# A change to a kernel

A Trainium2 kernel in raw Bass. Each change is traced through the code before it is run; then its result is given, and at the end why.

## The inputs

From the reference program:

~~~python
kernel_name = 'mk_vit_tower_cls_d1_tok_img2048_r4_b93541'
~~~

The reference program's inputs, by name, type and shape:

~~~text
x: float32 [64, 64, 64, 2]
cls_tok: float32 [1, 1, 512]
L0_tok_A: float32 [64, 64, 64, 2]
L0_tok_B: float32 [64, 64, 2]
L0_tok_log_dt: float32 [64, 1]
L0_attn_Wq: float32 [512, 512]
L0_attn_bq: float32 [512]
L0_attn_Wk: float32 [512, 512]
L0_attn_bk: float32 [512]
L0_attn_Wv: float32 [512, 512]
L0_attn_bv: float32 [512]
L0_attn_Wo: float32 [512, 512]
L0_attn_bo: float32 [512]
L0_ffn_Wg: float32 [8, 512]
L0_ffn_W1: float32 [1792, 512]
L0_ffn_W2: float32 [512, 1792]
L0_ffn_W3: float32 [1792, 512]
L0_ffn_A1: float32 [8, 32, 512]
L0_ffn_B1: float32 [8, 1792, 32]
L0_ffn_A2: float32 [8, 32, 1792]
L0_ffn_B2: float32 [8, 512, 32]
L0_ffn_A3: float32 [8, 32, 512]
L0_ffn_B3: float32 [8, 1792, 32]
~~~

## The kernel

This version passes the check below. Parts that the changes do not touch are left out, as marked.

~~~python
from contextlib import ExitStack
import concourse.bass as bass
from concourse import mybir
F32 = mybir.dt.float32
F16 = mybir.dt.float16
BF16 = mybir.dt.bfloat16
ACT = mybir.ActivationFunctionType
ALU = mybir.AluOpType
AX = mybir.AxisListType
P = 128
W_SCALE = 64.0
W_UNSCALE = 1.0 / W_SCALE
def tokenizer_phase(nc, arena, attn_w, attn_pair, spectra, kry_b, readout, log_dt, cls_rows, consts, tokens):
# ... lines 14 to 23 left out
    with ExitStack() as ctx:
        def sb(name, shape, dt):
            return ctx.enter_context(nc.sbuf_tensor(name, shape, dt))
        def sem(name):
            return ctx.enter_context(nc.semaphore(name))
# ... lines 29 to 55 left out
        ps = ctx.enter_context(nc.psum_tensor("ps_tok", [P, 8, 512], F32))
# ... lines 57 to 66 left out
        s_norm = sem("a_norms")
# ... lines 68 to 88 left out
        def bank(g, n):
            return ps[:, 2 * g + n, :]
        def bank4(g, n, m=P):
            return ps[:, 2 * g + n, 0:CH * m].rearrange("p (h m) -> p h m", m=m)
        def pairs(g, lo, hi):
            return ps[:, 2 * g:2 * g + 2, :].rearrange("p b (h m) -> p b h m", h=2)[:, :, :, lo:hi]
# ... lines 95 to 122 left out
        with nc.Block() as block:
            @block.sync
            def _(sp):
                for dst, src in ((eye32, eye32_d), (eye16, eye16_d), (two_eye, two_eye_d),
                                 (half_eye, half_eye_d), (ones16, ones16_d), (ones32, ones32_d)):
                    sp.dma_start(dst[:], src).then_inc(s_const, 16)
# ... lines 129 to 150 left out
            def _(act):
                def copy(out, src, scale):
                    return nc.scalar.activation(out, src, ACT.Copy, scale=scale)
                act.wait_ge(s_dt, 32)
                nc.scalar.activation(half_dt[:], half_dt[:], ACT.Exp).then_inc(s_dt, 1)
                def one_set(i, first):
# ... lines 157 to 159 left out
                    for s, (kind, k) in enumerate(rounds):
                        for g in (0, 2):
# ... lines 162 to 164 left out
                            for out, src, scale in copies(kind, k, g):
                                last = copy(out, src, scale)
# ... lines 167 to 177 left out
            def _(dve):
                def copy(out, src, scale):
                    if scale == 1.0:
                        return nc.vector.tensor_copy(out, src)
                    return nc.vector.tensor_scalar(out, src, scale, None, ALU.mult)
                dve.wait_ge(s_const, 16 * 6)
                dve.wait_ge(s_dt, 33)
                nc.vector.tensor_scalar(half_dt[:], half_dt[:], 0.5, None, ALU.mult).then_inc(s_dve, 1)
                dve.wait_ge(s_dve, 1)
                nc.vector.tensor_tensor(drive[:], drive[:], half_dt[:], ALU.mult).then_inc(s_dve, 1)
                dve.wait_ge(s_dve, 2)
                LINKS = 5
                def one_set(i, first):
                    count = [0]
                    def link(ins):
                        count[0] += 1
                        ins.then_inc(s_dve, 1)
                        dve.wait_ge(s_dve, i * LINKS + (count[0] + 2))
                    dve.wait_ge(s_raw, (i + 1) * 16)
                    dt_set = half_dt[:, bass.ds(i * SET, SET)]
                    nc.vector.tensor_tensor(minus_back[:], raw[:], dt_set.unsqueeze(2).broadcast_to([P, SET, P]),
                                            ALU.mult).then_inc(s_rawfree, 1)
                    dve.wait_ge(s_rawfree, i + 1)
                    link(nc.vector.tensor_scalar(minus_back[64:P, :, 0:64], minus_back[64:P, :, 0:64], -1.0, None,
                                                 ALU.mult))
                    nc.vector.tensor_tensor(minus_back[:], minus_back[:],
                                            eye32[:].unsqueeze(1).broadcast_to([P, SET, P]),
                                            ALU.subtract).then_inc(s_back, 1)
                    dve.wait_ge(s_back, i + 1)
                    nc.vector.tensor_reduce(row_sum[:], minus_back[:], AX.X, ALU.add,
                                            apply_absolute_value=True).then_inc(s_norm, 1)
                    dve.wait_ge(s_read, (i + 1) * 16)
                    nc.vector.tensor_scalar(read_t[64:P], read_t[64:P], -1.0, None, ALU.mult).then_inc(s_neg, 1)
                    dve.wait_ge(s_diag, 2 * i + 1)
                    nc.vector.tensor_reduce(col_max[:], ps[:, 0:8:2, :].rearrange("p b (h m) -> p b h m", m=P),
                                            AX.X, ALU.max)
                    link(nc.vector.tensor_reduce(row_max[:], ps[0:SET, 1, 0:P], AX.X, ALU.max))
                    nc.vector.tensor_scalar(row_diag[:], eye32[0:SET, 0:SET], row_max[:, 0:1], None,
                                            ALU.mult).then_inc(s_bcast, 1)
                    dve.wait_ge(s_diag, 2 * i + 2)
                    link(nc.vector.tensor_tensor(alpha[:], col_max[:], ps[:, 3, 0:SET], ALU.mult))
                    link(nc.vector.reciprocal(alpha[:], alpha[:]))
                    link(nc.vector.tensor_scalar(alpha[:], alpha[:], -1.0, None, ALU.mult))
                    nc.vector.tensor_tensor(inv16[:], minus_back[:],
                                            alpha[:].unsqueeze(2).broadcast_to([P, SET, P]),
                                            ALU.mult).then_inc(s_start, 1)
                    for s, (kind, k) in enumerate(rounds):
                        for g in (1, 3):
# ... lines 226 to 228 left out
                            for out, src, scale in copies(kind, k, g):
                                last = copy(out, src, scale)
                            last.then_inc(s_vec, 1)
                        if kind == "square" and k - 1 in SPLITS:
                            r = SPLITS.index(k - 1)
                            dve.wait_ge(s_ahi, i * 4 + (r + 1))
                            nc.vector.scalar_tensor_tensor(attn_lo[:, bass.ds(i, 1), r], attn_stage[:, r:r + 1],
                                                           W_SCALE, attn_hi[:, bass.ds(i, 1), r],
                                                           ALU.mult, ALU.subtract).then_inc(s_alo, 1)
                    assert count[0] == LINKS
# ... lines 239 to 242 left out
            def _(pe):
                mm = nc.tensor.matmul
                pe.wait_ge(s_const, 16 * 6)
                def one_set(i, first):
                    pe.wait_ge(s_abs, i + 1)
                    pe.wait_ge(s_norm, i + 1)
# ... lines 249 to 251 left out
                    for g in range(CHAINS):
                        mm(bank(g, 0), ones16[:], chain(corr16, g), start=True, stop=True)
                    nc.tensor.transpose(ps[0:SET, 1, 0:P], row_sum[:], eye32[:]).then_inc(s_diag, 1)
                    pe.wait_ge(s_bcast, i + 1)
                    mm(ps[:, 3, 0:SET], ones32[0:SET, :], row_diag[:], start=True, stop=True).then_inc(s_diag, 1)
                    pe.wait_ge(s_start, i + 1)
                    pe.wait_ge(s_neg, i + 1)
                    for s, (kind, k) in enumerate(rounds):
                        for g in range(CHAINS):
# ... lines 261 to 263 left out
                            if kind in ("corr16", "corr32"):
                                x, b = (inv16, minus_back16) if kind == "corr16" else (inv32, minus_back)
                                mm(bank(g, 0), eye16[:], two_eye[:], start=True, stop=False)
                                for j, h in enumerate(hs):
                                    last = mm(bank4(g, 0)[:, j], x[:, h], b[:, h], start=False, stop=j == CH - 1)
                            elif kind in ("inv16", "inv32"):
                                x, c = (inv16, corr16) if kind == "inv16" else (inv32, corr32)
                                final = kind == "inv32" and k == EXACT - 1
                                if final:
                                    mm(bank(g, 1), eye16[:], half_eye[:], start=True, stop=False)
                                for j, h in enumerate(hs):
                                    last = mm(bank4(g, 1)[:, j], c[:, h], x[:, h], start=not final, stop=not final or j == CH - 1)
# ... lines 276 to 278 left out
                            elif kind == "seed":
                                b = drive[:, bass.ds(i * SET + CH * g, CH)]
                                mm(bank(g, 1)[:, 0:CH], eye32[:], b, start=True, stop=False)
                                for j, h in enumerate(hs):
                                    last = mm(bank(g, 1)[:, j:j + 1], power_t[:, h],
                                              drive[:, bass.ds(i * SET + h, 1)], start=False, stop=j == CH - 1)
                            elif kind == "square":
                                n = 1 << k
                                for j, h in enumerate(hs):
                                    last = mm(pairs(g, 0, P + n)[:, j // 2, j % 2], power_t[:, h], wide[:, h, 0:P + n],
                                              start=True, stop=True)
                            elif kind == "last_double":
                                n = 1 << k
                                for j, h in enumerate(hs):
                                    last = mm(bank(g, j // 2)[:, (j % 2) * n:(j % 2 + 1) * n], power_t[:, h],
                                              krylov[:, h, 0:n], start=True, stop=True)
                            else:
                                for m in range(2):
                                    h = CH * g + 2 * k + m
                                    last = mm(bank(g, m)[0:CHANNELS], read_t[:, h], krylov[:, h, :], start=True,
                                              stop=True)
                            last.then_inc(s_pe, 1)
                one_set(0, True)
                with pe.Fori(1, SETS) as i:
                    one_set(i, False)
def attention_phase(nc, attn_pair, ffn_w, ffn_pair, biases, consts, tokens, mixed):
    eye32_d, eye_bf_d, causal_d, own_head_d = consts
    IMAGES, S, D = tokens.shape
    HEADS, DK = 16, 32
    QB = 4
    QUADS = IMAGES // QB
# ... lines 310 to 317 stand in the diff
            return ctx.enter_context(nc.sbuf_tensor(name, shape, dt))
        def sem(name):
            return ctx.enter_context(nc.semaphore(name))
        w_hi, w_lo = attn_pair
        f_hi, f_lo = ffn_pair
        PART = f_hi.shape[1] // QUADS
        stage = sb("b_stage", [P, PART], F32)
        bias = sb("bias", [P, 4, KT], F32)
        eye32 = sb("b_eye32", [P, P], F32)
        own_head = sb("own_head", [P, G], F32)
        eye_bf = sb("b_eye_bf", [S, S], BF16)
        causal = sb("causal", [S, KT * S], BF16)
        rows = sb("b_rows", [S, QB, D], F32)
        normed = sb("b_normed", [S, QB, D], F32)
        stats = sb("b_stats", [S, QB, 6], F32)
        mean = sb("b_mean", [S, QB], F32)
        gap = sb("b_gap", [S, QB], F32)
        spread = sb("b_spread", [S, QB], F32)
        var_eps = sb("b_var_eps", [S, QB], F32)
        rstd = sb("b_rstd", [S, QB], F32)
        minus_half = sb("b_minus_half", [S, QB], F32)
        x_hi = sb("b_x_hi", [P, 2, KT, T], F16)
        x_lo = sb("b_x_lo", [P, 2, KT, T], F16)
        q_t = sb("q_t", [P, 2, KT, T], F32)
# ... lines 342 to 351 stand in the diff
        c_lo = sb("c_lo", [P, KT, T], F16)
# ... lines 353 to 359 stand in the diff
        s_flo = sem("b_ffn_low")
        s_diag = sem("b_key_blocks")
        s_rows = sem("b_rows_loaded")
        s_resid = sem("b_resid_loaded")
        s_stored = sem("b_mixed_stored")
        s_stats = sem("b_stats")
        s_var = sem("b_variance")
        s_rstd = sem("b_rstd")
        s_normed = sem("b_normed")
# ... lines 369 to 374 stand in the diff
        s_exp = sem("b_exponentials")
        s_pt = sem("b_probs_turned")
        s_pt_act = sem("b_probs_t_act")
        s_pt_dve = sem("b_probs_t_dve")
        s_ctx = sem("b_contexts")
        s_norm = sem("b_contexts_normed")
        KINDS = {"xt": "AD", "ct": "AD", "q": "A", "k": "A", "v": "A", "vt": "D", "wo": "A", "ot": "D"}
        s_unit = {k: sem(f"b_{k}_products") for k in KINDS}
# ... lines 383 to 390 stand in the diff
                                                          ("q", 1, "ot", -1), ("k", 1, "xt", 2))):
            order = [x for j in range(4) for x in ((heavy, of, j), (light, light_of, j))]
            SLOTS[f"A{b}"] = order[0:5]
            SLOTS[f"B{b}"] = [order[5], order[6], order[7]]
        def units(name, q, prev, nxt, nxt2):
            here = {-1: prev, 1: nxt, 2: nxt2}
            return [(kind, q + of, j) for kind, of, j in SLOTS[name] if here[of]]
        START = [("xt", 0), ("v", 0), ("q", 0), ("vt", 0), ("k", 0), ("xt", 1)]
        FINISH = [("ct", QUADS - 1), ("wo", QUADS - 1), ("ot", QUADS - 1)]
        def whole(kinds):
            return [(kind, n, j) for kind, n in kinds for j in range(4)]
        def run_quads(eng, prologue, quad, epilogue):
            prologue()
            quad(0, 0, False, True, True)
            with eng.Fori(0, (QUADS - 4) // 2) as i:
                quad(i * 2 + 1, 1, True, True, True)
                quad(i * 2 + 2, 0, True, True, True)
            quad(QUADS - 3, 1, True, True, True)
# ... lines 409 to 411 left out
        with nc.Block() as block:
            @block.sync
            def _(sp):
# ... lines 415 to 425 left out
                def store(n):
                    sp.wait_ge(s_copy["ot", "D"], count(n, 3, 4))
# ... lines 428 to 430 left out
                def load_rows(n):
                    sp.wait_ge(s_normed, count(n - 1, 3, 4))
                    sp.dma_start(rows[:], tokens[bass.ds(n * QB, QB)].rearrange("b s d -> s b d")).then_inc(s_rows, 16)
                load_resid(0)
                load_rows(1)
                load_rows(2)
                load_part(1)
                with sp.Fori(0, QUADS - 3) as n:
                    load_rows(n + 3)
                    store(n)
                    sp.wait_ge(s_stored, n * 16 + 16)
                    load_resid(n + 1)
                    load_part(n + 2)
                for n in range(QUADS - 3, QUADS):
                    store(n)
                    sp.wait_ge(s_stored, n * 16 + 16)
                    if n + 1 < QUADS:
                        load_resid(n + 1)
                    if n + 2 < QUADS:
                        load_part(n + 2)
# ... lines 451 to 457 stand in the diff
                    pool.wait_ge(s_var, n + 1)
                    nc.gpsimd.tensor_tensor(rstd[:], var_eps[:], minus_half[:], ALU.pow).then_inc(s_rstd, 1)
                def quad(q, par, prev, nxt, nxt2):
                    pool.wait_ge(s_copy["k", "A"], count(q, 3, 4))
                    for b in range(QB):
                        if prev or b:
                            pool.wait_ge(s_scores, count(q, b - 1, QB))
                        keys = k_t[:, par, :, b * S:(b + 1) * S].unsqueeze(2).broadcast_to([P, KT, G, S])
                        mine = own_head[:].unsqueeze(1).unsqueeze(3).broadcast_to([P, KT, G, S])
                        nc.gpsimd.tensor_tensor(k_diag[:], keys, mine, ALU.mult).then_inc(s_diag, 1)
                        if nxt2 and b == 1:
                            root(q + 2)
                def prologue():
                    root(0)
                    root(1)
                run_quads(pool, prologue, quad, lambda: None)
            @block.scalar
# ... lines 475 to 481 stand in the diff
                    elif kind in ("q", "k", "v"):
                        b = bias[:, "qkv".index(kind), j:j + 1]
                        dst = v_t[:, j] if kind == "v" else (q_t if kind == "q" else k_t)[:, par, j]
                        ins = nc.scalar.activation(dst, src[:, 0:T], ACT.Identity, bias=b,
                                                   scale=W_UNSCALE)
                    else:
                        ins = nc.scalar.activation(o_t[:, j], src[:, 0:T], ACT.Identity, bias=bias[:, 3, j:j + 1],
                                                   scale=W_UNSCALE)
                    ins.then_inc(s_copy[kind, "A"], 1)
                def fill(which, par):
                    for kind, n, j in which:
                        if "A" in KINDS[kind]:
                            copy_unit(kind, n, 1 - par, j)
                def prologue():
                    act.wait_ge(s_const, 80)
                    fill(whole(START[:1]), 0)
                    fill(whole(START[1:]), 1)
                def quad(q, par, prev, nxt, nxt2):
                    for b in range(QB):
                        beside = units(f"A{b}", q, prev, nxt, nxt2)
                        fill(beside[:3], par)
                        act.wait_ge(s_shift, count(q, b, QB))
                        nc.scalar.activation(probs[:], probs[:], ACT.Exp, scale=DK ** -0.5).then_inc(s_exp, 1)
                        fill(beside[3:], par)
                        act.wait_ge(s_pt, count(q, b, QB))
                        nc.scalar.activation(probs_t[:, 0:2], ps[0:S, SCORES:SCORES + 2, 0:G * S]
                                             .rearrange("p t (g k) -> p t g k", g=G), ACT.Copy).then_inc(s_pt_act, 1)
                        fill(units(f"B{b}", q, prev, nxt, nxt2), par)
                        if b == 1:
                            act.wait_ge(s_part, q * 16 + 16)
                            nc.scalar.activation(f_hi[:, bass.ds(q * PART, PART)], stage[:], ACT.Copy,
                                                 scale=W_SCALE).then_inc(s_fhi, 1)
                run_quads(act, prologue, quad, lambda: fill(whole(FINISH), 0))
            @block.vector
# ... lines 516 to 522 stand in the diff
                        ins = nc.vector.tensor_tensor(lo[:, j], src[:, 0:T], hi[:, j], ALU.subtract)
                    elif kind == "vt":
                        ins = nc.vector.tensor_copy(v_rows[:, par, j, :, 0:DK],
                                                    src[0:S].rearrange("p (h d) -> p h d", d=DK))
                    else:
                        if j == 0:
                            dve.wait_ge(s_resid, n * 16 + 16)
                        ins = nc.vector.tensor_tensor(resid[:, j], src[0:S], resid[:, j], ALU.add)
                    ins.then_inc(s_copy[kind, "D"], 1)
                def fill(which, par):
                    for kind, n, j in which:
                        if "D" in KINDS[kind]:
                            copy_unit(kind, n, 1 - par, j)
                def ln_stats(n, bs):
                    if bs[0] == 0:
                        dve.wait_ge(s_rows, n * 16 + 16)
                    for b in bs:
                        nc.vector.bn_stats(stats[:, b], rows[:, b]).then_inc(s_stats, 1)
                    if bs[-1] < QB - 1:
                        return
                    dve.wait_ge(s_stats, count(n, 3, 4))
                    tt = nc.vector.tensor_tensor
                    tt(mean[:], stats[:, :, 1], stats[:, :, 4], ALU.add)
                    tt(gap[:], stats[:, :, 1], stats[:, :, 4], ALU.subtract)
                    tt(spread[:], stats[:, :, 2], stats[:, :, 5], ALU.add).then_inc(s_moments, 1)
                    dve.wait_ge(s_moments, n * 2 + 1)
                    nc.vector.tensor_scalar(mean[:], mean[:], 0.5, None, ALU.mult)
                    tt(gap[:], gap[:], gap[:], ALU.mult)
                    nc.vector.tensor_scalar(spread[:], spread[:], 1.0 / D, EPS, ALU.mult,
                                            ALU.add).then_inc(s_moments, 1)
                    dve.wait_ge(s_moments, n * 2 + 2)
                    nc.vector.scalar_tensor_tensor(var_eps[:], gap[:], 0.25, spread[:], ALU.mult,
                                                   ALU.add).then_inc(s_var, 1)
                def ln_rows(n, bs):
                    if bs[0] == 0:
                        dve.wait_ge(s_rstd, n + 1)
                    for b in bs:
# ... lines 560 to 566 stand in the diff
                        ln_rows(n, (0, 1, 2, 3))
                        if n == 0:
                            fill(whole(START[:1]), 0)
                    fill(whole(START[1:]), 1)
                def quad(q, par, prev, nxt, nxt2):
                    for b in range(QB):
                        dve.wait_ge(s_scores, count(q, b, QB))
                        scores = ps[0:S, SCORES:SCORES + KT, 0:G * S].rearrange("p t (g k) -> p t g k", g=G)
                        nc.vector.tensor_reduce(top[:], scores, AX.X, ALU.max).then_inc(s_top, 1)
                        dve.wait_ge(s_top, count(q, b, QB))
# ... lines 577 to 582 stand in the diff
                        fill(units(f"B{b}", q, prev, nxt, nxt2), par)
                        if nxt2 and b == 0:
                            ln_stats(q + 2, (0, 1))
                            ln_stats(q + 2, (2, 3))
                        if nxt2 and b in (1, 2):
                            ln_rows(q + 2, (2 * b - 2, 2 * b - 1))
                        if b == 1:
                            dve.wait_ge(s_fhi, q + 1)
# ... lines 591 to 618 stand in the diff
                        for b in range(QB):
                            last = nc.tensor.transpose(out[:, b * S:(b + 1) * S], normed[:, b, j * P:(j + 1) * P],
                                                       eye32[0:S, 0:S])
                    elif kind == "ct":
                        if j == 0:
                            pe.wait_ge(s_norm, count(n, 3, 4))
                        for b in range(QB):
                            flat = context[:, b].rearrange("p h d -> p (h d)")
                            last = nc.tensor.transpose(out[:, b * S:(b + 1) * S], flat[:, j * P:(j + 1) * P],
                                                       eye32[0:S, 0:S])
                    elif kind in ("q", "k", "v", "wo"):
                        m = ("q", "k", "v", "wo").index(kind)
                        hi, lo = (c_hi, c_lo) if kind == "wo" else (x_hi[:, 1 - par], x_lo[:, 1 - par])
                        src = "ct" if kind == "wo" else "xt"
                        if j == 0 and kind in ("v", "wo"):
                            pe.wait_ge(s_copy[src, "A"], count(n, 3, 4))
                            pe.wait_ge(s_copy[src, "D"], count(n, 3, 4))
                        for k in range(KT):
                            for i, (a, x) in enumerate(((w_hi, hi), (w_hi, lo), (w_lo, hi))):
                                last = mm(out[:, 0:T], a[:, m, k, j * P:(j + 1) * P], x[:, k],
                                          start=k == 0 and i == 0, stop=k == KT - 1 and i == 2)
                    elif kind == "vt":
                        if j == 0:
                            pe.wait_ge(s_copy["v", "A"], count(n, 3, 4))
                        for t in range(KT):
                            last = nc.tensor.transpose(out[0:S, t * P:(t + 1) * P], v_t[:, t, j * S:(j + 1) * S],
                                                       eye32[:])
                    else:
                        if j == 0:
                            pe.wait_ge(s_copy["wo", "A"], count(n, 3, 4))
                        for t in range(KT):
                            last = nc.tensor.transpose(out[0:S, t * P:(t + 1) * P], o_t[:, t, j * S:(j + 1) * S],
                                                       eye32[:])
                    last.then_inc(s_unit[kind], 1)
                def fill(which, par):
                    for kind, n, j in which:
                        unit(kind, n, j, par)
                def prologue():
# ... lines 657 to 663 stand in the diff
                            pe.wait_ge(s_pt_act, count(q, b - 1, QB))
                            pe.wait_ge(s_pt_dve, count(q, b - 1, QB))
                        for t in range(KT):
                            mm(ps[0:S, SCORES + t, 0:G * S], eye_bf[:], causal[:], start=True, stop=False)
                        pe.wait_ge(s_diag, count(q, b, QB))
                        for t in range(KT):
                            last = mm(ps[0:S, SCORES + t, 0:G * S], q_t[:, par, t, b * S:(b + 1) * S],
                                      k_diag[:, t].rearrange("p g k -> p (g k)"), start=False, stop=True)
                        last.then_inc(s_scores, 1)
                        fill(units(f"A{b}", q, prev, nxt, nxt2), par)
                        pe.wait_ge(s_exp, count(q, b, QB))
                        for t in range(KT):
                            for g in range(G):
                                last = nc.tensor.transpose(ps[0:S, SCORES + t, g * S:(g + 1) * S], probs[:, t, g],
                                                           eye32[0:S, 0:S])
                        last.then_inc(s_pt, 1)
                        fill(units(f"B{b}", q, prev, nxt, nxt2), par)
                        pe.wait_ge(s_pt_act, count(q, b, QB))
                        pe.wait_ge(s_pt_dve, count(q, b, QB))
                        if b == 0:
                            pe.wait_ge(s_copy["vt", "D"], count(q, 3, 4))
# ... lines 685 to 692 stand in the diff
    eye32_d, iota_d, select_d = consts
    TOKENS, D = mixed.shape
    E, R = 8, 32
    ER = E * R
    F = 1792
    KT, FT, ET = D // P, F // P, ER // P
    PAIRS = FT // 2
    T = 208
    BLOCKS = TOKENS // T
    TR = 104
    TT = T // TR
    EPS = 1e-5
    BIG = 3e38
    HEAD = 2 * KT * ER + KT * E
    PAIR = 2 * KT * 2 * P + 2 * ET * 2 * P + 2 * ER
    W2_AT = HEAD + PAIRS * PAIR
    B2_AT = W2_AT + FT * D
    WIDTH = B2_AT + ET * D
# ... lines 711 to 718 left out
    with ExitStack() as ctx:
        def sb(name, shape, dt):
            return ctx.enter_context(nc.sbuf_tensor(name, shape, dt))
        def sem(name):
            return ctx.enter_context(nc.semaphore(name))
# ... lines 724 to 771 left out
        ps = ctx.enter_context(nc.psum_tensor("ps_ffn", [P, 8, 512], F32))
        def bank(n):
            return ps[:, n, 0:2 * T].rearrange("p (a t) -> p a t", a=2)
# ... lines 775 to 783 left out
        names = ("const", "whi", "wlo", "rows", "resid", "stored", "stats", "moments", "var", "rstd", "normed",
                 "ones", "xt", "xhi", "xlo", "logits", "router", "drop", "odds", "route", "rt", "rhi", "rlo",
                 "expand", "exp_act", "low", "ahi", "alo", "am", "first", "second", "silu", "scaled", "y", "yhi",
                 "ylo", "sum", "shi", "slo", "acc0", "acc1", "masked", "mhi", "mlo", "down", "ot", "turned", "added")
        S = {n: sem("f_" + n) for n in names}
# ... lines 789 to 813 left out
        with nc.Block() as block:
            @block.sync
            def _(sp):
                sp.dma_start(rows[:], token_rows(mixed, 0)).then_inc(S["rows"], 16)
                for dst, src in ((eye32, eye32_d), (iota, iota_d), (select, select_d)):
                    sp.dma_start(dst[:], src).then_inc(S["const"], 16)
                sp.dma_start(resid[:], token_rows(mixed, 0)).then_inc(S["resid"], 16)
                for c, (start, width) in enumerate(CHUNKS):
# ... lines 822 to 825 left out
                    if c == 3:
                        sp.wait_ge(S["xt"], 2)
# ... lines 828 to 832 left out
                with sp.Fori(0, BLOCKS - 2) as n:
                    sp.wait_ge(S["xt"], at(n + 1, 2, 1))
# ... lines 835 to 855 left out
            def _(act):
# ... lines 857 to 862 left out
                def route_copy(n):
                    act.wait_ge(S["rt"], at(n, 1, 0))
                    cp(route_hi[:], ps[0:32, 1, 0:T], ACT.Copy).then_inc(S["rhi"], 1)
# ... lines 866 to 872 left out
                def read_out(slot, n, p, first):
# ... lines 874 to 878 left out
                    src = y1[:] if slot else y0[:, 2 * par:2 * par + 2]
                    cp(y_hi[:, par, slot], src, ACT.Copy).then_inc(S["yhi"], 1)
# ... lines 881 to 885 left out
                def prep_all(n):
                    for u in range(2):
                        act.wait_ge(S["xt"], at(n, 2, u))
# ... lines 889 to 895 left out
                def body(n, first, nxt):
# ... lines 897 to 904 left out
                    if nxt:
                        for u in range(2):
                            act.wait_ge(S["xt"], at(n + 1, 2, u))
# ... lines 908 to 910 left out
                    if nxt:
# ... lines 912 to 917 left out
                    for u in range(2):
                        act.wait_ge(S["down"], at(n, 2, u))
                        cp(o_t[:, 2 * u:2 * u + 2], bank(DOWN + u), ACT.Copy, scale=W_UNSCALE).then_inc(S["ot"], 1)
                run_blocks(act, prologue, body, lambda: None)
            @block.vector
            def _(dve):
                tt, ts, stt = nc.vector.tensor_tensor, nc.vector.tensor_scalar, nc.vector.scalar_tensor_tensor
                ROUTER = 13
                def spread_e(small):
                    return small.unsqueeze(2).broadcast_to([TR, TT, E])
                def split(c):
# ... lines 929 to 931 left out
                    stt(lo, stage[:, c % 2, 0:width], W_SCALE, hi, ALU.mult, ALU.subtract).then_inc(S["wlo"], 1)
                def ln_stats(n):
# ... lines 934 to 937 left out
                    tt(mean[:], stats[:, :, 1], stats[:, :, 4], ALU.add)
                    tt(gap[:], stats[:, :, 1], stats[:, :, 4], ALU.subtract)
                    tt(spread[:], stats[:, :, 2], stats[:, :, 5], ALU.add).then_inc(S["moments"], 1)
                    dve.wait_ge(S["moments"], n * 2 + 1)
                    ts(mean[:], mean[:], 0.5, None, ALU.mult)
                    tt(gap[:], gap[:], gap[:], ALU.mult)
                    ts(spread[:], spread[:], 1.0 / D, EPS, ALU.mult, ALU.add).then_inc(S["moments"], 1)
                    dve.wait_ge(S["moments"], n * 2 + 2)
                    stt(var_eps[:], gap[:], 0.25, spread[:], ALU.mult, ALU.add).then_inc(S["var"], 1)
                def ln_rows(n):
                    dve.wait_ge(S["rstd"], n + 1)
                    for b in range(TT):
                        last = ts(rows[:, b], rows[:, b], mean[:, b:b + 1], rstd[:, b:b + 1],
                                  ALU.subtract, ALU.mult)
# ... lines 952 to 957 left out
                def router(n):
                    count = [0]
                    def link(ins):
                        count[0] += 1
                        ins.then_inc(S["router"], 1)
                        dve.wait_ge(S["router"], at(n, ROUTER, count[0] - 1))
                    dve.wait_ge(S["logits"], n + 1)
                    link(ts(logits[:], ps[0:TR, 0, 0:TT * E].rearrange("p (a e) -> p a e", e=E), W_UNSCALE, None,
                            ALU.mult))
                    link(nc.vector.tensor_reduce(best[:], logits[:], AX.X, ALU.max))
                    link(tt(rank[:], logits[:], spread_e(best[:]), ALU.is_lt))
                    link(stt(rank[:], rank[:], float(E), iota[:], ALU.mult, ALU.add))
                    link(nc.vector.tensor_reduce(first_at[:], rank[:], AX.X, ALU.min))
                    link(tt(route[:, :, 0:E], iota[:], spread_e(first_at[:]), ALU.is_equal))
                    link(stt(logits2[:], route[:, :, 0:E], -BIG, logits[:], ALU.mult, ALU.add))
                    link(nc.vector.tensor_reduce(best2[:], logits2[:], AX.X, ALU.max))
                    tt(drop[:], best2[:], best[:], ALU.subtract).then_inc(S["drop"], 1)
                    link(tt(rank[:], logits2[:], spread_e(best2[:]), ALU.is_lt))
                    link(stt(rank[:], rank[:], float(E), iota[:], ALU.mult, ALU.add))
                    link(nc.vector.tensor_reduce(first_at[:], rank[:], AX.X, ALU.min))
                    tt(route[:, :, E:2 * E], iota[:], spread_e(first_at[:]), ALU.is_equal)
                    dve.wait_ge(S["odds"], n + 1)
                    link(ts(total[:], odds[:], 1.0, None, ALU.add))
                    link(nc.vector.reciprocal(route[:, :, 2 * E], total[:]))
                    tt(route[:, :, 2 * E + 1], odds[:], route[:, :, 2 * E], ALU.mult).then_inc(S["route"], 1)
                    assert count[0] == ROUTER
                def route_low(n):
                    dve.wait_ge(S["rhi"], n + 1)
                    tt(route_lo[:], ps[0:32, 1, 0:T], route_hi[:], ALU.subtract).then_inc(S["rlo"], 1)
                def mask_low_rank(n):
                    dve.wait_ge(S["exp_act"], at(n, 2, 1))
                    for m in range(2):
                        dve.wait_ge(S["ahi"], at(n, 2, m))
                        stt(a_lo[:], bank(2 + m), W_UNSCALE, a_hi[:], ALU.mult, ALU.subtract).then_inc(S["alo"], 1)
                        dve.wait_ge(S["alo"], at(n, 2, m))
                        for slot in range(2):
                            tt(am_hi[:, slot, m], a_hi[:], mask[:, 2 * slot], ALU.mult)
                            last = tt(am_lo[:, slot, m], a_lo[:], mask[:, 2 * slot], ALU.mult)
                        last.then_inc(S["am"], 1)
                def read_out(slot, n, p, first):
# ... lines 998 to 1000 left out
                    tt(gate[:], gate[:], weight[:, slot].unsqueeze(1).broadcast_to([P, 2, T]),
                       ALU.mult).then_inc(S["scaled"], 1)
                    dve.wait_ge(S["scaled"], at(n, 2 * PAIRS, k))
                    dst = y1[:] if slot else y0[:, 2 * par:2 * par + 2]
                    if slot == 0 and p < 2 and not first:
                        dve.wait_ge(S["turned"], at(n - 1, 2, 1))
                    stt(dst, bank(2 * par + 1), W_UNSCALE, gate[:], ALU.mult, ALU.mult).then_inc(S["y"], 1)
                    dve.wait_ge(S["yhi"], at(n, 2 * PAIRS, k))
                    tt(y_lo[:, par, slot], dst, y_hi[:, par, slot], ALU.subtract).then_inc(S["ylo"], 1)
                    if slot:
                        tt(y1[:], y1[:], y0[:, 2 * par:2 * par + 2], ALU.add).then_inc(S["sum"], 1)
# ... lines 1012 to 1014 left out
                def masked(n):
                    dve.wait_ge(S["acc1"], n + 1)
                    stt(m_32[:], bank(A2), W_UNSCALE, mask[:, 0], ALU.mult, ALU.mult)
                    stt(gate[:], bank(A2 + 1), W_UNSCALE, mask[:, 1], ALU.mult, ALU.mult).then_inc(S["masked"], 2)
                    dve.wait_ge(S["masked"], at(n, 3, 1))
                    tt(m_32[:], m_32[:], gate[:], ALU.add).then_inc(S["masked"], 1)
                    dve.wait_ge(S["mhi"], n + 1)
                    tt(m_lo[:], m_32[:], m_hi[:], ALU.subtract).then_inc(S["mlo"], 1)
                def add_rows(n):
                    dve.wait_ge(S["resid"], n * 16 + 16)
                    for u in range(TT):
                        dve.wait_ge(S["turned"], at(n, 2, u))
                        tt(resid[:, u], ps[0:TR, DOWN + u, :], resid[:, u], ALU.add).then_inc(S["added"], 1)
# ... lines 1028 to 1036 left out
                def body(n, first, nxt):
# ... lines 1038 to 1040 left out
                    for p in range(PAIRS):
# ... lines 1042 to 1047 left out
                        if nxt and p == 1:
                            ln_stats(n + 1)
                        if nxt and p == 3:
                            ln_rows(n + 1)
                    if nxt:
                        x_low(n + 1)
                    masked(n)
                    if nxt:
# ... lines 1056 to 1060 left out
            def _(pe):
                mm = nc.tensor.matmul
                def triple(out_ap, col, x, xl, start, stop, skip=False):
                    hi, lo = halves(col, P)
                    mm(out_ap, hi, x, start=start, stop=False, skip_group_check=skip)
                    mm(out_ap, hi, xl, start=False, stop=False, skip_group_check=skip)
                    return mm(out_ap, lo, x, start=False, stop=stop, skip_group_check=skip)
# ... lines 1068 to 1105 left out
                def turn_rows(n):
                    pe.wait_ge(S["normed"], n + 1)
                    for u in range(2):
# ... lines 1109 to 1112 left out
                        last.then_inc(S["xt"], 1)
                def logit(n):
                    pe.wait_ge(S["xlo"], at(n, 2, 1))
                    for b in range(TT):
                        for k in range(KT):
                            hi, lo = halves(2 * KT * ER + k * E, E)
                            xs = slice(b * TR, (b + 1) * TR)
                            o = ps[0:TR, 0, b * E:(b + 1) * E]
                            mm(o, x_hi[:, k, xs], hi, start=k == 0, stop=False)
                            mm(o, x_hi[:, k, xs], lo, start=False, stop=False)
                            last = mm(o, x_lo[:, k, xs], hi, start=False, stop=k == KT - 1)
# ... lines 1124 to 1131 left out
                def turn_route(n):
                    pe.wait_ge(S["route"], n + 1)
                    for b in range(TT):
                        last = nc.tensor.transpose(ps[0:32, 1, b * TR:(b + 1) * TR], route[:, b],
                                                   eye32[0:TR, 0:TR])
                    last.then_inc(S["rt"], 1)
                def expand(n):
                    pe.wait_ge(S["rlo"], n + 1)
                    for m, b in enumerate((0, 1, 4, 5)):
                        for t in range(2):
                            o = bank(b)[:, t]
                            s = select[:, 2 * m + t]
                            if m < 3:
                                last = mm(o, s, route_hi[:], start=t == 0, stop=t == 1)
                            else:
                                mm(o, s, route_hi[:], start=t == 0, stop=False)
                                last = mm(o, s, route_lo[:], start=False, stop=t == 1)
                        last.then_inc(S["expand"], 1)
                def turn_out(n):
                    for u in range(TT):
                        pe.wait_ge(S["ot"], at(n, 2, 1))
                        for k in range(KT):
                            last = nc.tensor.transpose(ps[0:TR, DOWN + u, k * P:(k + 1) * P],
                                                       o_t[:, k, u * TR:(u + 1) * TR], eye32[:])
                        last.then_inc(S["turned"], 1)
# ... lines 1157 to 1163 left out
                def body(n, first, nxt):
# ... lines 1165 to 1175 left out
                    if nxt:
# ... lines 1177 to 1188 left out
                    if nxt:
# ... lines 1190 to 1194 left out
                    if nxt:
                        turn_route(n + 1)
                    down(2, range(FT // 2, FT))
                    if nxt:
# ... lines 1199 to 1224 left out
def kernel(**inputs):
# ... lines 1226 to 1256 left out
    arrays = {
# ... lines 1258 to 1260 left out
        "log_dt": np.broadcast_to(a["L0_tok_log_dt"].reshape(1, 64), (128, 64)),
        "cls_rows": np.broadcast_to(a["cls_tok"].reshape(1, 512), (64, 512)),
# ... lines 1263 to 1274 left out
        "iota": np.broadcast_to(np.arange(8, dtype=np.float32), (104, 2, 8)),
# ... lines 1276 to 1286 left out
~~~

## The check

Each version is built for the chip and then run in the instruction-level simulator with its race detector on. The run must end, and the outputs must be finite and agree with the reference within bounds. A version can fail by a data race, a semaphore race, a deadlock, NaN or inf, wrong values, a read of memory that it has not written, or a refusal by the build. The simulator fills memory that was never written with NaN and refuses most reads of bytes that still belong to an earlier tile. The race detector takes semaphore waits and drains, with what follows from them, as order. Queue order serves between TensorE's matmuls and transposes, except in the row-tile case below; on another engine it does not order a compute instruction's write after an earlier compute instruction's read, whatever the distance. It also counts as data races, when nothing orders them, two engines on one PSUM bank and 32-partition quadrant, reads included; two matmuls from different row tiles of one tiling mode into one bank and quadrant; and two Pool instructions in which different Q7 cores both read or both write the same 16 partitions, the cores being counted from each operand's start partition. A wait on an engine's compute instruction covers its earlier compute instructions. Most reads of SBUF or PSUM bytes last written under another tensor's name are refused, padding included.

## Change 1, to the kernel above

~~~diff
--- before.py
+++ after.py
@@ -310,8 +310,6 @@
     T = QB * S
     KT = D // P
     G = P // DK
-    HB = HEADS // 2
-    V1 = DK + 1
     EPS = 1e-5
     with ExitStack() as ctx:
         def sb(name, shape, dt):
@@ -342,10 +340,11 @@
         k_t = sb("k_t", [P, 2, KT, T], F32)
         k_diag = sb("k_diag", [P, KT, G, S], F32)
         v_t = sb("v_t", [P, KT, T], F32)
-        v_rows = sb("v_rows", [S, 2, QB, HEADS, V1], F32)
+        v_rows = sb("v_rows", [S, 2, QB, HEADS, DK], F32)
         top = sb("top", [S, KT, G], F32)
         probs = sb("probs", [S, KT, G, S], F32)
         probs_t = sb("probs_t", [S, KT, G, S], F32)
+        sums = sb("sums", [S, KT, G], F32)
         recip = sb("recip", [S, HEADS], F32)
         context = sb("context", [S, QB, HEADS, DK], F32)
         c_hi = sb("c_hi", [P, KT, T], F16)
@@ -353,7 +352,7 @@
         o_t = sb("o_t", [P, KT, T], F32)
         resid = sb("resid", [S, QB, D], F32)
         ps = ctx.enter_context(nc.psum_tensor("ps_attn", [P, 8, 512], F32))
-        SCORES, CTX, WORK = 0, 4, 6
+        SCORES, CTX, PROJECT, TURN = 0, 4, 5, 7
         s_const = sem("b_const")
         s_part = sem("b_ffn_part_loaded")
         s_fhi = sem("b_ffn_high")
@@ -369,6 +368,7 @@
         s_ones = sem("b_ones")
         s_moments = sem("b_moments")
         s_top = sem("b_maxima")
+        s_sums = sem("b_softmax_sums")
         s_recip = sem("b_recips")
         s_scores = sem("b_scores")
         s_shift = sem("b_shifted")
@@ -383,8 +383,8 @@
         s_copy = {(k, e): sem(f"b_{k}_copied_{e}") for k, es in KINDS.items() for e in es}
         def count(n, j, per):
             return n * per + (j + 1)
-        def work(kind):
-            return ps[:, WORK + (kind not in ("q", "k", "v", "wo")), :]
+        def work(kind, j):
+            return ps[:, PROJECT + j % 2 if kind in ("q", "k", "v", "wo") else TURN, :]
         HEAVY = ("q", "k", "v", "wo")
         SLOTS = {}
         for b, (heavy, of, light, light_of) in enumerate((("v", 1, "ct", -1), ("wo", -1, "vt", 1),
@@ -451,7 +451,6 @@
             @block.gpsimd
             def _(pool):
                 nc.gpsimd.memset(minus_half[:], -0.5).then_inc(s_ones, 1)
-                nc.gpsimd.memset(v_rows[:, :, :, :, DK:V1], 1.0).then_inc(s_ones, 1)
                 pool.wait_ge(s_ones, 1)
                 pool.wait_ge(s_const, 80)
                 def root(n):
@@ -475,7 +474,7 @@
             def _(act):
                 def copy_unit(kind, n, par, j):
                     act.wait_ge(s_unit[kind], count(n, j, 4))
-                    src = work(kind)
+                    src = work(kind, j)
                     if kind in ("xt", "ct"):
                         dst = x_hi[:, 1 - par] if kind == "xt" else c_hi
                         ins = nc.scalar.activation(dst[:, j], src[:, 0:T], ACT.Copy)
@@ -516,7 +515,7 @@
             def _(dve):
                 def copy_unit(kind, n, par, j):
                     dve.wait_ge(s_unit[kind], count(n, j, 4))
-                    src = work(kind)
+                    src = work(kind, j)
                     if kind in ("xt", "ct"):
                         hi, lo = (x_hi[:, 1 - par], x_lo[:, 1 - par]) if kind == "xt" else (c_hi, c_lo)
                         dve.wait_ge(s_copy[kind, "A"], count(n, j, 4))
@@ -560,7 +559,6 @@
                         nc.vector.tensor_scalar(normed[:, b], rows[:, b], mean[:, b:b + 1], rstd[:, b:b + 1],
                                                 ALU.subtract, ALU.mult).then_inc(s_normed, 1)
                 def prologue():
-                    dve.wait_ge(s_ones, 2)
                     for n in range(2):
                         ln_stats(n, (0, 1))
                         ln_stats(n, (2, 3))
@@ -577,6 +575,8 @@
                         nc.vector.tensor_tensor(probs[:], scores, top[:].unsqueeze(3).broadcast_to([S, KT, G, S]),
                                                 ALU.subtract).then_inc(s_shift, 1)
                         fill(units(f"A{b}", q, prev, nxt, nxt2), par)
+                        dve.wait_ge(s_exp, count(q, b, QB))
+                        nc.vector.tensor_reduce(sums[:], probs[:], AX.X, ALU.add).then_inc(s_sums, 1)
                         dve.wait_ge(s_pt, count(q, b, QB))
                         nc.vector.tensor_copy(probs_t[:, 2:4], ps[0:S, SCORES + 2:SCORES + 4, 0:G * S]
                                               .rearrange("p t (g k) -> p t g k", g=G)).then_inc(s_pt_dve, 1)
@@ -591,28 +591,28 @@
                             nc.vector.scalar_tensor_tensor(f_lo[:, bass.ds(q * PART, PART)], stage[:], W_SCALE,
                                                            f_hi[:, bass.ds(q * PART, PART)], ALU.mult,
                                                            ALU.subtract).then_inc(s_flo, 1)
+                        dve.wait_ge(s_sums, count(q, b, QB))
+                        nc.vector.reciprocal(recip[:].rearrange("p (t g) -> p t g", g=G),
+                                             sums[:]).then_inc(s_recip, 1)
+                        dve.wait_ge(s_recip, count(q, b, QB))
                         dve.wait_ge(s_ctx, count(q, b, QB))
-                        sums = ps[0:S, CTX:CTX + 2, 0:HB * V1].rearrange("p m (h d) -> p m h d", d=V1)
-                        nc.vector.reciprocal(recip[:].rearrange("p (m h) -> p m h", m=2),
-                                             sums[:, :, :, DK]).then_inc(s_recip, 1)
-                        dve.wait_ge(s_recip, count(q, b, QB))
-                        nc.vector.tensor_tensor(context[:, b].rearrange("p (m h) d -> p m h d", m=2),
-                                                sums[:, :, :, 0:DK],
-                                                recip[:].rearrange("p (m h) -> p m h", m=2).unsqueeze(3)
-                                                .broadcast_to([S, 2, HB, DK]), ALU.mult).then_inc(s_norm, 1)
+                        nc.vector.tensor_tensor(context[:, b],
+                                                ps[0:S, CTX].rearrange("p (h d) -> p h d", d=DK),
+                                                recip[:].unsqueeze(2).broadcast_to([S, HEADS, DK]),
+                                                ALU.mult).then_inc(s_norm, 1)
                 run_quads(dve, prologue, quad, lambda: fill(whole(FINISH), 0))
             @block.tensor
             def _(pe):
                 mm = nc.tensor.matmul
-                recent = [None, None]
+                recent = [None] * 3
                 def unit(kind, n, j, par):
-                    w = int(kind not in HEAVY)
+                    w = j % 2 if kind in HEAVY else 2
                     before = recent[w]
                     if before is not None:
                         for e in KINDS[before[0]]:
                             pe.wait_ge(s_copy[before[0], e], count(before[1], before[2], 4))
                     recent[w] = (kind, n, j)
-                    out = work(kind)
+                    out = work(kind, j)
                     if kind == "xt":
                         if j == 0:
                             pe.wait_ge(s_normed, count(n, 3, 4))
@@ -657,7 +657,7 @@
                     pe.wait_ge(s_const, 80)
                     fill(whole(START), 1)
                 def quad(q, par, prev, nxt, nxt2):
-                    recent[:] = [("k", q, 3), ("xt", q + 1, 3) if nxt else ("ot", q - 2, 3)]
+                    recent[:] = [("k", q, 2), ("k", q, 3), ("xt", q + 1, 3) if nxt else ("ot", q - 2, 3)]
                     pe.wait_ge(s_copy["q", "A"], count(q, 3, 4))
                     for b in range(QB):
                         if prev or b:
@@ -685,8 +685,7 @@
                         if prev or b:
                             pe.wait_ge(s_norm, count(q, b - 1, QB))
                         for h in range(HEADS):
-                            out = ps[0:S, CTX + h // HB, (h % HB) * V1:(h % HB + 1) * V1]
-                            last = mm(out, probs_t[:, h // G, h % G], v_rows[:, par, b, h], start=True, stop=True)
+                            last = mm(ps[0:S, CTX, h * DK:(h + 1) * DK], probs_t[:, h // G, h % G], v_rows[:, par, b, h], start=True, stop=True)
                         last.then_inc(s_ctx, 1)
                 run_quads(pe, prologue, quad, lambda: fill(whole(FINISH), 0))
 def expert_phase(nc, weights, ready_pair, consts, mixed, out):
~~~

### Trace

1. The diff, hunk by hunk.
 - `HB` and `V1` go.
 - `v_rows` shrinks to [S, 2, QB, HEADS, DK], and a new `sums` [S, KT, G] F32 appears.
 - Banks become SCORES 0-3, CTX 4, PROJECT 5-6, TURN 7. CTX was 4-5 and WORK 6-7.
 - A new semaphore `s_sums` is added.
 - `work(kind, j)` picks bank 5 + j%2 for q/k/v/wo, otherwise bank 7.
 - Pool loses the ones memset, with its increment of `s_ones`.
 - ACT and DVE `copy_unit` call `work(kind, j)`.
 - DVE loses `dve.wait_ge(s_ones, 2)`.
 - DVE gains a wait on `s_exp` and a `tensor_reduce` of `probs` into `sums`.
 - The reciprocal now reads `sums` and moves ahead of the `s_ctx` wait. The normalisation reads bank 4 only.
 - PE `recent` has three entries, with a new reset in `quad`.
 - The context matmuls write 32 columns per head in bank 4.

2. Shapes. `HEADS * DK` = 16 × 32 = 512 fp32, which is exactly one 2 KiB bank, so head 15 ends at column 512 and no matmul crosses a bank. The conditional in `work` parses as `(PROJECT + j % 2) if ... else TURN`, giving 5, 6 or 7. `v_rows` loses 2·4·16·4 = 512 bytes per partition and `sums` adds 64, so space falls. `ps[0:S, CTX]` is [S, 512] and splits into (h d). `recip` viewed as (t g) puts head h at t = h//4, g = h%4, which is the index in `probs_t[:, h // G, h % G]`. The mapping agrees.

3. Does the sum equal the old ones-column? The old column summed `probs_t` over its partitions, which are keys. `probs` is [query, t, g, key], and AX.X reduces the key axis. Same sum, in fp32. The reduce follows `dve.wait_ge(s_exp, count(q, b, QB))`, so it reads the exponentials and not the shifted scores.

4. `v_rows` and `s_ones`. The ones were the only bytes not written by vt copies. A vt copy writes `v_rows[:, par, j, :, 0:DK]`, now the whole row for image j. PE reads after `pe.wait_ge(s_copy["vt", "D"], count(q, 3, 4))`, so all four images are in place, under that name. `s_ones` now reaches 1. Pool waits for 1, and the printed DVE wait for 2 is gone, so nothing is left hanging. DVE never reads `minus_half`, so the dropped wait guarded only the ones.

5. Bank reuse on PE. Prologue: v0 j=0 goes to bank 5 with `recent[0]` None; j=1 to bank 6, None; j=2 to bank 5, waiting for the v copy count(0,0,4) = 1; j=3 to bank 6, waiting for 2. q0 j=0 then waits for v j=2, count 3, and q0 j=1 for v j=3, count 4. Each bank waits for its own last occupant. xt and vt share entry 2 and bank 7, waiting for every engine in `KINDS`.

6. The reset in `quad`. At quad 0 the last heavy units were k0 j=2 (bank 5) and j=3 (bank 6), and the last light was xt1 j=3: this matches `("k", q, 2), ("k", q, 3), ("xt", q+1, 3)`. In a middle quad, slots A3/B3 of quad q-1 ran k for q and xt for q+1: match. In the last quad `nxt` is False. Quad QUADS-2 had `nxt2` False, so its last light unit was ot of q-2, j=3: match. There only ct, wo and ot of q-1 run, with wo j=0 waiting on k j=2. FINISH continues from the state Python left. Closed.

7. Does PE running one unit further ahead break a buffer once protected by the single-bank wait? x copies are waited for at j == 0 of v, which precedes q and k. vt waits v count(n,3,4); ot waits wo count(n,3,4); scores wait q count(q,3,4), and Pool waits for k. For overwrites, ACT and DVE copies wait on `s_unit`, raised by PE after its earlier readers of `v_t`, `o_t`, `c_hi` and x. `k_t` of quad q-1 is read by Pool, and PE's scores waited on `s_diag` before later k units. All hold without the old lockstep.

8. New DVE reuse: `probs`. The reduce reads `probs` for b, and the subtract for b+1 overwrites it. DVE waits on `s_sums` count(q, b, QB) before the reciprocal, so the read is complete. PE's reads are covered by `s_pt`, as printed.

9. `sums`: the reduce for b+1 overwrites what reciprocal b read. `dve.wait_ge(s_recip, count(q, b, QB))` stands between them.

10. `recip` is the sharper question. Formerly the reciprocal followed `s_ctx`, and PE had waited `s_norm` of b-1 before those matmuls. Now the reciprocal precedes `s_ctx`. What orders reciprocal b+1, a write, after normalisation b, a read? PE's scores for b+1 follow ctx(b), whose only wait is for `s_norm` of b-1, so `s_scores` gives nothing. But DVE waits on `s_sums` for b+1, raised by a DVE reduce issued after normalisation b, and a wait on an engine's compute instruction covers its earlier compute instructions. The `s_top` wait of b+1 does the same. Across quads the count runs on: q·4+b+1. Ordered.

11. `context[:, b]` for quad q overwrites data ct of q-1 reads. Those transposes are in A0/B0, ahead of ctx(q,0) on PE, and the write still follows `s_ctx`.

12. PSUM collisions and accumulation. The Trainium skill's PSUM page says two engines may not touch one bank and quadrant at once, reads included. Bank 4: PE writes ctx(b) after `s_norm` b-1, and DVE reads after `s_ctx` b. Banks 5 and 6: PE and ACT only, alternating through `s_unit` and `s_copy`. Bank 7: DVE's xt/ct read waits for ACT's copy. All 16 context matmuls use start and stop; a later start in bank 4 clears bits but not data, per the same page, and no head accumulates. The normalisation has one PSUM tensor input, which is legal.

13. Deadlock? DVE's new wait for `s_exp` comes after `s_shift` and the A fill. ACT's exp needs `s_shift` and `beside[:3]`, whose units PE produces before its own `s_exp` wait. DVE already waited on `s_pt`, which PE raises only after `s_exp`. No new cycle. `s_sums` has one incrementer.

14. Weighing: no fault found. The riskiest access is reciprocal b+1 writing `recip` ahead of `s_ctx`, closed by `dve.wait_ge(s_sums, count(q, b, QB))`. The second is the heavy-bank reset, which matches in the first, middle and last quads. The version is expected to pass.

Verdict before the run: it passes the check (chance of passing: 91 in 100).

### Result

The version passed the check.

## Why change 1 passed

A near version failed with a data race:

~~~text
PsumBankConflict: PSUM bank conflict (core 0): DVE READ(ps_attn) and the earlier PE WRITE(ps_attn) both use PSUM bank 0, partitions 0-31, and nothing orders them: the earlier instruction is PE instruction #2629 and engine DVE is only synchronized with PE instructions through #2624.
Prior Instruction I-4729 :  PE Matmult wait:S[b_key_blocks]>=2 out=[dt.float32@ps_attn_set:[[4096, 65], [1, 260]]] in=[dt.float32@k_diag_set:[[1040, 128], [1, 260]], dt.float32@q_t_set+65:[[2080, 128], [1, 65]]] start_tensor_calc=False stop_tensor_calc=True tile_size=(128, 128) tile_position=(0, 0) 
[cut]
~~~

From that version to this one (the hunks that bear on the fault; 8 others are left out):

~~~diff
--- before.py
+++ after.py
@@ -353,6 +353,5 @@
         resid = sb("resid", [S, QB, D], F32)
         ps = ctx.enter_context(nc.psum_tensor("ps_attn", [P, 8, 512], F32))
-        SCORES, PROJECT, TURN = 0, 4, 6
-        sums = ps[0:S, SCORES:SCORES + KT, G * S:G * (S + V1)].rearrange("p t (g d) -> p t g d", d=V1)
+        SCORES, CTX, PROJECT, TURN = 0, 4, 5, 7
         s_const = sem("b_const")
         s_part = sem("b_ffn_part_loaded")
@@ -592,19 +592,20 @@
                                                            f_hi[:, bass.ds(q * PART, PART)], ALU.mult,
                                                            ALU.subtract).then_inc(s_flo, 1)
+                        dve.wait_ge(s_sums, count(q, b, QB))
+                        nc.vector.reciprocal(recip[:].rearrange("p (t g) -> p t g", g=G),
+                                             sums[:]).then_inc(s_recip, 1)
+                        dve.wait_ge(s_recip, count(q, b, QB))
                         dve.wait_ge(s_ctx, count(q, b, QB))
-                        nc.vector.reciprocal(recip[:].rearrange("p (t g) -> p t g", g=G),
-                                             sums[:, :, :, DK]).then_inc(s_recip, 1)
-                        dve.wait_ge(s_recip, count(q, b, QB))
-                        nc.vector.tensor_tensor(context[:, b].rearrange("p (t g) d -> p t g d", g=G),
-                                                sums[:, :, :, 0:DK],
-                                                recip[:].rearrange("p (t g) -> p t g", g=G).unsqueeze(3)
-                                                .broadcast_to([S, KT, G, DK]), ALU.mult).then_inc(s_norm, 1)
+                        nc.vector.tensor_tensor(context[:, b],
+                                                ps[0:S, CTX].rearrange("p (h d) -> p h d", d=DK),
+                                                recip[:].unsqueeze(2).broadcast_to([S, HEADS, DK]),
+                                                ALU.mult).then_inc(s_norm, 1)
                 run_quads(dve, prologue, quad, lambda: fill(whole(FINISH), 0))
             @block.tensor
             def _(pe):
                 mm = nc.tensor.matmul
-                recent = [None] * 4
+                recent = [None] * 3
                 def unit(kind, n, j, par):
-                    w = 2 * (kind not in HEAVY) + j % 2
+                    w = j % 2 if kind in HEAVY else 2
                     before = recent[w]
                     if before is not None:
@@ -686,5 +686,5 @@
                             pe.wait_ge(s_norm, count(q, b - 1, QB))
                         for h in range(HEADS):
-                            last = mm(sums[:, h // G, h % G], probs_t[:, h // G, h % G], v_rows[:, par, b, h], start=True, stop=True)
+                            last = mm(ps[0:S, CTX, h * DK:(h + 1) * DK], probs_t[:, h // G, h % G], v_rows[:, par, b, h], start=True, stop=True)
                         last.then_inc(s_ctx, 1)
                 run_quads(pe, prologue, quad, lambda: fill(whole(FINISH), 0))
~~~

The normalisation reads the context sums on DVE while PE already runs on. After ctx of image b, PE's next scores group waits for `s_pt_act`, `s_pt_dve`, `s_diag` and, at the start of a quad, the q copies, but not for `s_norm`. What keeps that safe is the bank: `ps[0:S, CTX]` with CTX = 4, while scores write `SCORES + t`, banks 0-3. The next writer of bank 4 is ctx of the next image, behind `pe.wait_ge(s_norm, count(q, b - 1, QB))`. Work units use banks 5-7.

The near version put the sums in the spare columns of the scores banks: `ps[0:S, SCORES:SCORES + KT, G * S:G * (S + V1)]`. Its message names a PE write of 260 columns in bank 0 with `wait:S[b_key_blocks]>=2`, which is the first scores matmul of image 1. Synchronisation through #2624 fits the `s_ctx` wait of image 0: four causal matmuls lie between it and #2629. The DVE read is likely the reciprocal or the multiply over `sums` of image 0. Different columns do not help. The check, and the Trainium skill's PSUM page, count a bank and quadrant, not addresses.

On a chip. No chip run of this version is shown, and a pass in the simulator leaves that open.

The trace in hindsight. The forecast was right. Step 12 decided it: bank 4 alternates through `s_norm` and `s_ctx`, apart from scores in banks 0-3. It did not spell out that scores of the next image may run during the bank 4 read.

Step 10 is false in "whose only wait is for `s_norm` of b-1": the lines before ctx also wait for `s_pt_act`, `s_pt_dve` and, at b == 0, the vt copies. Those follow DVE work older than normalisation b, so its closing by `s_sums` holds.

The bank-reset and byte counts recompute: 512 bytes saved, 64 added. The pass settles the checker's view of the `recip` reuse and the three-entry `recent`. Step 6 rested in part on left-out lines: the calls of the last two quads, with their `nxt` and `nxt2` flags, are in the unprinted tail of `run_quads`, so its account of them was inferred.

To carry over. When a matmul result is moved between PSUM banks, list every PE write that can run between its completion and the reader's end, and compare by bank and quadrant rather than by columns.
